# Pre-normalised relational graph layer with feed-forward block and residual

A Trainium2 kernel in Tile, and a series of changes to it. Each change is traced through the code, then its result is given.

The kernel normalises five 128-row blocks of x, stores the rectified rows in h_dram, and adds the self product to z. Edges sorted by destination are cut into 21 windows (20 of 30 nodes and 9 tiles, one of 25 nodes and 8 tiles); each tile is gathered from h_dram on GpSimd, scaled by its weights, and summed into PSUM by one-hot matmuls per relation and node. A build-time list driven by `now`, `landed` and `run_until` interleaves those tiles with self products, weight sums, relation products, layer norms and the feed-forward steps, and TensorE and SP keep that program order. SBUF, PSUM and DRAM tiles carry the data, and the framework derives every wait from the traced reads and writes. Edges that overflow their windows are counted in n_out, and a `tc.If` block then restores z from z_kept and recomputes every block.

## The reference

~~~python
import numpy as np
import jax
import jax.numpy as jnp
def _softmax(x, axis=-1):
    return jax.nn.softmax(x, axis=axis)
def _gelu(x):
    return jax.nn.gelu(x, approximate=True)
def _silu(x):
    return jax.nn.silu(x)
def _sigmoid(x):
    return jax.nn.sigmoid(x)
def _layernorm(x, axis=-1, eps=1e-05):
    m = jnp.mean(x, axis=axis, keepdims=True)
    v = jnp.var(x, axis=axis, keepdims=True)
    return (x - m) / jnp.sqrt(v + eps)
def _scatter_add(tgt, idx, src, axis=0):
    return tgt.at[idx].add(src)
def _segment_sum(src, seg, n):
    return jax.ops.segment_sum(src, seg, n)
kernel_name = 'mk_gnn_preln_d1_gnn_r16_d8cdef'
def setup_inputs(seed: int=0):
    np.random.seed(seed)
    _w = jnp.asarray
    def _rec_inputs():
        import jax
        import jax.numpy as jnp
        _gk = jax.random.key(seed)
        x = -0.0002117 + 1 * jax.random.normal(jax.random.fold_in(_gk, 1), (625, 512), jnp.float32)
        _s = jax.random.randint(jax.random.fold_in(_gk, 2), (10000,), 0, 625, jnp.int32)
        _d = jax.random.randint(jax.random.fold_in(_gk, 3), (10000,), 0, 625, jnp.int32)
        _loop = jnp.arange(625, dtype=jnp.int32)
        src = jnp.concatenate([_s, _d, _loop])
        dst = jnp.concatenate([_d, _s, _loop])
        _o = jnp.argsort(dst, stable=True)
        src = src[_o]
        dst = dst[_o]
        edge_type_4 = jax.random.randint(jax.random.fold_in(_gk, 12), (20625,), 0, 4, jnp.int32)
        edge_weight = jax.random.uniform(jax.random.fold_in(_gk, 13), (20625,), jnp.float32, 0.0, 0.999995)
        return (x, src, dst, edge_type_4, edge_weight)
    x, src, dst, edge_type_4, edge_weight = _rec_inputs()
    def _L0_gnn_setup():
        import jax, jax.numpy as jnp
        import numpy as np
        DIM = 512
        NUM_REL = 4
        N_NODES = 3125
        N_EDGES = 10000
        def _layer_norm(x, g, b, eps=1e-05):
            mu = jnp.mean(x, axis=-1, keepdims=True)
            var = jnp.mean((x - mu) ** 2, axis=-1, keepdims=True)
            return (x - mu) * jax.lax.rsqrt(var + eps) * g + b
        key = jax.random.key(seed)
        ks = jax.random.split(key, 16)
        s = 1.0 / np.sqrt(DIM)
        inp = {'x': jax.random.normal(ks[0], (N_NODES, DIM), jnp.float32), 'edge_index': jax.random.randint(ks[1], (2, N_EDGES), 0, N_NODES, jnp.int32), 'edge_type': jax.random.randint(ks[2], (N_EDGES,), 0, NUM_REL, jnp.int32), 'edge_weight': jax.random.uniform(ks[3], (N_EDGES,), jnp.float32), 'W_self': jax.random.uniform(ks[4], (DIM, DIM), jnp.float32, -s, s), 'b_self': jnp.zeros((DIM,), jnp.float32), 'W_rel': jax.random.uniform(ks[5], (NUM_REL, DIM, DIM), jnp.float32, -s, s), 'b_rel': jnp.zeros((NUM_REL, DIM), jnp.float32), 'ln1_g': jnp.ones((DIM,), jnp.float32), 'ln1_b': jnp.zeros((DIM,), jnp.float32), 'ln2_g': jnp.ones((DIM,), jnp.float32), 'ln2_b': jnp.zeros((DIM,), jnp.float32), 'W_ffn1': jax.random.uniform(ks[6], (DIM, 2 * DIM), jnp.float32, -s, s), 'b_ffn1': jnp.zeros((2 * DIM,), jnp.float32), 'W_ffn2': jax.random.uniform(ks[7], (2 * DIM, DIM), jnp.float32, -1.0 / np.sqrt(2 * DIM), 1.0 / np.sqrt(2 * DIM)), 'b_ffn2': jnp.zeros((DIM,), jnp.float32)}
        return inp
    _L0_gnn_all = _L0_gnn_setup()
    _L0_gnn_in = {k: v for k, v in _L0_gnn_all.items() if k in ('W_self', 'b_self', 'W_rel', 'b_rel', 'ln1_g', 'ln1_b', 'ln2_g', 'ln2_b', 'W_ffn1', 'b_ffn1', 'W_ffn2', 'b_ffn2')}
    del _L0_gnn_all
    return {'x': x, 'src': src, 'dst': dst, 'edge_type_4': edge_type_4, 'edge_weight': edge_weight, 'L0_gnn_W_self': _L0_gnn_in['W_self'], 'L0_gnn_b_self': _L0_gnn_in['b_self'], 'L0_gnn_W_rel': _L0_gnn_in['W_rel'], 'L0_gnn_b_rel': _L0_gnn_in['b_rel'], 'L0_gnn_ln1_g': _L0_gnn_in['ln1_g'], 'L0_gnn_ln1_b': _L0_gnn_in['ln1_b'], 'L0_gnn_ln2_g': _L0_gnn_in['ln2_g'], 'L0_gnn_ln2_b': _L0_gnn_in['ln2_b'], 'L0_gnn_W_ffn1': _L0_gnn_in['W_ffn1'], 'L0_gnn_b_ffn1': _L0_gnn_in['b_ffn1'], 'L0_gnn_W_ffn2': _L0_gnn_in['W_ffn2'], 'L0_gnn_b_ffn2': _L0_gnn_in['b_ffn2']}
def reference(x, src, dst, edge_type_4, edge_weight, L0_gnn_W_self, L0_gnn_b_self, L0_gnn_W_rel, L0_gnn_b_rel, L0_gnn_ln1_g, L0_gnn_ln1_b, L0_gnn_ln2_g, L0_gnn_ln2_b, L0_gnn_W_ffn1, L0_gnn_b_ffn1, L0_gnn_W_ffn2, L0_gnn_b_ffn2):
    import jax
    import jax.numpy as jnp
    def _L0_gnn_ref(x, edge_index, edge_type, edge_weight, W_self, b_self, W_rel, b_rel, ln1_g, ln1_b, ln2_g, ln2_b, W_ffn1, b_ffn1, W_ffn2, b_ffn2):
        import jax, jax.numpy as jnp
        import numpy as np
        DIM = 512
        NUM_REL = 4
        N_NODES = 3125
        N_EDGES = 10000
        def _layer_norm(x, g, b, eps=1e-05):
            mu = jnp.mean(x, axis=-1, keepdims=True)
            var = jnp.mean((x - mu) ** 2, axis=-1, keepdims=True)
            return (x - mu) * jax.lax.rsqrt(var + eps) * g + b
        n = x.shape[0]
        src, dst = (edge_index[0], edge_index[1])
        xs = x[src]
        total_msg = jnp.zeros_like(xs)
        for r in range(NUM_REL):
            w_r = jnp.where(edge_type == r, edge_weight, 0.0)
            total_msg = total_msg + (xs @ W_rel[r] + b_rel[r]) * w_r[:, None]
        agg = jax.ops.segment_sum(total_msg, dst, num_segments=n)
        deg = jax.ops.segment_sum(edge_weight, dst, num_segments=n)
        agg = agg / jnp.maximum(deg, 1.0)[:, None]
        h = x @ W_self + b_self + agg
        x1 = _layer_norm(x + h, ln1_g, ln1_b)
        ffn = jax.nn.gelu(x1 @ W_ffn1 + b_ffn1, approximate=False) @ W_ffn2 + b_ffn2
        out = _layer_norm(x1 + ffn, ln2_g, ln2_b)
        return out
    edge_index = jnp.stack([src, dst])
    h = jnp.maximum(_layernorm(x, axis=-1), 0.0)
    x = x + _L0_gnn_ref(h, edge_index, edge_type_4, edge_weight, L0_gnn_W_self, L0_gnn_b_self, L0_gnn_W_rel, L0_gnn_b_rel, L0_gnn_ln1_g, L0_gnn_ln1_b, L0_gnn_ln2_g, L0_gnn_ln2_b, L0_gnn_W_ffn1, L0_gnn_b_ffn1, L0_gnn_W_ffn2, L0_gnn_b_ffn2)
    return x
_drawn_inputs = setup_inputs
def setup_inputs(seed=0):
    import zlib
    import numpy as np
    out = dict(_drawn_inputs(seed))
    spreads = {'L0_gnn_b_self': (0.0, 0.1),
     'L0_gnn_b_rel': (0.0, 0.1),
     'L0_gnn_ln1_g': (1.0, 0.2),
     'L0_gnn_ln1_b': (0.0, 0.1),
     'L0_gnn_ln2_g': (1.0, 0.2),
     'L0_gnn_ln2_b': (0.0, 0.1),
     'L0_gnn_b_ffn1': (0.0, 0.417),
     'L0_gnn_b_ffn2': (0.0, 0.1)}
    factors = {}
    for name, (base, spread) in spreads.items():
        noise = np.random.default_rng([zlib.crc32(name.encode()), seed]).standard_normal(out[name].shape)
        drawn = base * np.exp(spread * noise) if base else spread * noise
        out[name] = jnp.asarray(drawn.astype(out[name].dtype))
    for name, factor in factors.items():
        out[name] = (out[name] * factor).astype(out[name].dtype)
    return out
~~~

## The kernel

This version passes the check below.

~~~python
from contextlib import ExitStack
import math
import concourse.bass as bass
import concourse.tile as tile
from concourse import mybir
from concourse.masks import make_identity
from concourse._compat import with_exitstack
F32 = mybir.dt.float32
F32R = mybir.dt.float32r
I32 = mybir.dt.int32
BF16 = mybir.dt.bfloat16
AF = mybir.ActivationFunctionType
ALU = mybir.AluOpType
P = 128
def group_tiles(n_nodes, n_free, nodes):
    q = nodes / n_nodes
    return math.ceil((nodes + n_free * q + 5.0 * math.sqrt(n_free * q * (1.0 - q)) + 1.0) / P)
@with_exitstack
def gnn_layer(ctx, tc, x, edges, w_self, w_rel, w_ffn1, w_ffn2, rows_in, bf1_in, out, n_edges):
    nc = tc.nc
    N, D = out.shape
    R = w_rel.shape[0]
    F = w_ffn1.shape[1]
    NT = -(-n_edges // P)
    NB = -(-N // P)
    NP = NB * P
    OFF = NP - N
    KD = D // P
    KF = F // P
    EPS = 1e-5
    GN = 30
    NG = -(-N // GN)
    GK = R * GN
    tiles = [group_tiles(N, n_edges - N, min(GN, N - g * GN)) for g in range(NG)]
    GT = tiles[0]
    t0 = [sum(tiles[:g]) for g in range(NG + 1)]
    T = t0[-1]
    FAR = 4096.0
    PE, DVE, ACT, SP = (mybir.EngineType.PE, mybir.EngineType.DVE, mybir.EngineType.Activation,
                        mybir.EngineType.SP)
    const = ctx.enter_context(tc.tile_pool(name="const", bufs=1))
    work = ctx.enter_context(tc.tile_pool(name="work", bufs=2))
    edge = ctx.enter_context(tc.tile_pool(name="edge", bufs=3))
    dram = ctx.enter_context(tc.tile_pool(name="dram", bufs=1, space=bass.MemoryType.DRAM))
    ps = ctx.enter_context(tc.tile_pool(name="ps", bufs=4, space=bass.MemoryType.PSUM))
    ps_acc = ctx.enter_context(tc.tile_pool(name="ps_acc", bufs=2, space=bass.MemoryType.PSUM))
    ps_agg = ctx.enter_context(tc.tile_pool(name="ps_agg", bufs=1, space=bass.MemoryType.PSUM))
    ps_one = ctx.enter_context(tc.tile_pool(name="ps_one", bufs=1, space=bass.MemoryType.PSUM))
    early_stack = ctx.enter_context(ExitStack())
    early = early_stack.enter_context(tc.tile_pool(name="early", bufs=1))
    xs = const.tile([P, NB, D], F32, name="xs")
    ed = const.tile([P, NT, 4], I32, name="ed")
    eg = const.tile([P, NG * GT, 4], I32, name="eg")
    wr_sb = const.tile([P, R, KD, D], F32, name="wr_sb")
    brel = const.tile([R + 1, D], F32, name="brel")
    rows = const.tile([P, 5 * D], F32, name="rows")
    ws_sb = early.tile([P, KD, D], F32, name="ws_sb")
    bf1 = const.tile([P, KF], F32, name="bf1")
    w1_sb = const.tile([P, KD, F], F32, name="w1_sb")
    def load_x(b0, b1):
        nc.sync.dma_start(xs[:, b0:b1, :], x[b0 * P:b1 * P, :].rearrange("(b p) d -> p b d", p=P))
    def load_rows(to, n0, n1):
        nc.sync.dma_start(to, bass.AP(tensor=rows_in.tensor, offset=rows_in.offset + n0,
                                      ap=[[0, P], [1, n1 - n0]]))
    def load_group(g, e0):
        nc.sync.dma_start(
            eg[:, t0[g]:t0[g + 1], :].rearrange("p t c -> p (t c)"),
            edges[bass.ds(e0, tiles[g] * P), :].rearrange("(p t) c -> p (t c)", p=P))
    load_x(0, 1)
    load_x(1, 3)
    load_x(3, NB)
    nc.sync.dma_start(ed, edges[0:NT * P, :].rearrange("(p t) c -> p t c", p=P))
    load_group(0, 0)
    nc.sync.dma_start(ws_sb, w_self.rearrange("(k p) n -> p k n", p=P))
    nc.sync.dma_start(brel, rows_in[:, 0:(R + 1) * D].rearrange("o (r d) -> (o r) d", r=R + 1))
    nc.sync.dma_start(bf1, bf1_in)
    g1_bc, b1_bc, g2_bc, b2_bc, bf2_bc = (rows[:, i * D:(i + 1) * D] for i in range(5))
    ident = const.tile([P, P], F32, name="ident")
    make_identity(nc, ident)
    ones = const.tile([P, 1], F32, name="ones")
    nc.vector.memset(ones, 1.0)
    half = const.tile([P, 1], F32, name="half")
    nc.vector.memset(half, -0.5)
    rs_col = const.tile([P, 1], F32, name="rs_col")
    nc.vector.memset(rs_col, -8192.0)
    key_row = const.tile([P, P], F32, name="key_row")
    nc.gpsimd.iota(key_row, pattern=[[1, P]], base=0, channel_multiplier=0,
                   allow_small_or_imprecise_dtypes=True)
    base_row = const.tile([P, NG * GT], F32, name="base_row")
    nc.gpsimd.iota(base_row, pattern=[[GN, NG], [0, GT]], base=0, channel_multiplier=0,
                   allow_small_or_imprecise_dtypes=True)
    def variance(in_, name):
        st = work.tile([P, 6], F32, tag="bn", name=f"st_{name}")
        nc.vector.bn_stats(st, in_)
        mv = work.tile([P, 2], F32, tag="mv", name=f"mv_{name}", bufs=6)
        nc.vector.bn_aggr(mv, st)
        t = work.tile([P, 3], F32, tag="rs", name=f"rs_{name}", bufs=6)
        nc.vector.tensor_scalar(t[:, 0:1], mv[:, 1:2], EPS, None, op0=ALU.add)
        return mv[:, 0:1], t
    RS = -8192.0
    def rsqrt_scaled(t):
        v, y, a = (t[:, j:j + 1] for j in range(3))
        nc.vector.tensor_scalar(y.bitcast(I32), v.bitcast(I32), 1, None, op0=ALU.logical_shift_right)
        nc.vector.tensor_scalar(y.bitcast(I32), y.bitcast(I32), -1.0, float(0x5F3759DF),
                                op0=ALU.mult, op1=ALU.add)
        for three in (3.0, 12.0, 768.0):
            nc.vector.scalar_tensor_tensor(a, y, v, y, op0=ALU.mult, op1=ALU.mult)
            nc.vector.scalar_tensor_tensor(y, a, three, y, op0=ALU.subtract, op1=ALU.mult)
        return y
    def rsqrt_pow(t, scale):
        v, y = t[:, 0:1], t[:, 1:2]
        nc.gpsimd.tensor_tensor(y, v, half, op=ALU.pow)
        if scale:
            nc.gpsimd.tensor_tensor(y, y, rs_col, op=ALU.mult)
        return y
    def transposed(dest, in_, name):
        p = ps.tile([P, KD, P], F32, tag="ps", name=f"tp_{name}")
        for k in range(KD):
            nc.tensor.transpose(p[:, k, :], in_[:, k * P:(k + 1) * P], ident)
        nc.scalar.copy(dest, p)
    def store_block(to, i, rows_):
        if i > 0:
            nc.sync.dma_start(to[i * P - OFF:(i + 1) * P - OFF, :], rows_)
            return
        whole = (P - OFF) // 16 * 16
        nc.sync.dma_start(to[0:whole, :], rows_[OFF:OFF + whole])
        nc.sync.dma_start(to[whole:P - OFF, :], rows_[OFF + whole:])
    z = const.tile([P, NB, D], F32, name="z")
    hT = early.tile([P, KD, NP], F32, name="hT")
    h_dram = dram.tile([N, D], F32, name="h_dram")
    z_kept = dram.tile([NP, D], F32, name="z_kept")
    def pre_norm(i, mean, t):
        rstd = rsqrt_pow(t, False)
        nb_ = work.tile([P, 1], F32, tag="nb", name=f"nb_{i}", bufs=4)
        nc.vector.tensor_scalar(nb_, mean, rstd, -1.0, op0=ALU.mult, op1=ALU.mult)
        nc.scalar.activation(z[:, i, :], xs[:, i, :], AF.Relu, bias=nb_, scale=rstd)
        store_block(h_dram, i, z[:, i, :])
    def self_part(i):
        p = ps.tile([P, D], F32, tag="ps", name=f"pz_{i}")
        for k in range(KD):
            nc.tensor.matmul(p, hT[:, k, i * P:(i + 1) * P], ws_sb[:, k, :],
                             start=(k == 0), stop=(k == KD - 1))
        nc.vector.tensor_add(z[:, i, :], p, z[:, i, :])
    begin = const.tile([1, NG], I32, name="begin")
    def count_below():
        dst = early.tile([P, NT], F32, name="dst")
        nc.vector.tensor_copy(dst, ed[:, :, 1])
        lt = early.tile([P, NG, NT], BF16, name="lt")
        limits = base_row.rearrange("p (g t) -> p g t", t=GT)[:, :, 0:1]
        nc.vector.tensor_tensor(lt, dst.unsqueeze(1).to_broadcast([P, NG, NT]),
                                limits.to_broadcast([P, NG, NT]), op=ALU.is_lt)
        cnt = early.tile([P, NG], F32, name="cnt")
        nc.vector.reduce_sum(cnt, lt, axis=mybir.AxisListType.X)
        return cnt
    def begins(cnt):
        p = ps.tile([P, D], F32, tag="ps", name="pbegin")
        nc.tensor.matmul(p[0:1, :NG], ones, cnt, start=True, stop=True)
        nc.vector.tensor_copy(begin, p[0:1, :NG])
    loaded = 1
    def load_later(t, ms):
        nonlocal loaded
        def after_tile(to, from_):
            nc.vector.tensor_copy(to[:, 0:1], ms[:, 0:1])
            nc.sync.dma_start(to, from_)
        if t in LOADS_WR:
            r = LOADS_WR.index(t)
            for k in range(KD):
                after_tile(wr_sb[:, r, k, :], w_rel[r, k * P:(k + 1) * P, :])
        if t in LOADS_G:
            i = LOADS_G.index(t)
            loaded = min(NG, i * 4 + 5)
            for g in range(i * 4 + 1, loaded):
                load_group(g, nc.sync.value_load(begin[0:1, g:g + 1], min_val=0, max_val=n_edges))
        if t in LOADS_W1:
            k = LOADS_W1.index(t)
            after_tile(w1_sb[:, k, :], w_ffn1[k * P:(k + 1) * P, :])
        if t in LOADS_W2:
            f = LOADS_W2.index(t) * 2
            for f_ in (f, f + 1):
                after_tile(w2_sb[:, f_, :], w_ffn2[f_ * P:(f_ + 1) * P, :])
    LOADS_G = [-1, 6, 12, 18, 24]
    LOADS_WR = [5, 12, 19, 26]
    LOADS_W1 = [38, 42, 46, 50]
    LOADS_W2 = [53, 56, 59, 62]
    fl = const.tile([P, 2, NG * GT], F32, name="fl")
    key = const.tile([P, NG * GT], F32, name="key")
    bad = const.tile([P, NG * GT], F32, name="bad")
    wgt = eg[:, :, 3].bitcast(F32)
    def edge_columns(ga, gb):
        s = slice(t0[ga], t0[gb])
        d0, typ = fl[:, 0, s], fl[:, 1, s]
        nc.vector.tensor_copy(fl[:, :, s], eg[:, s, 1:3].rearrange("p t c -> p c t"))
        nc.vector.tensor_sub(d0, d0, base_row[:, s])
        nc.vector.tensor_scalar(bad[:, s], d0, 0.0, None, op0=ALU.is_lt)
        nc.vector.scalar_tensor_tensor(bad[:, s], d0, GN - 0.5, bad[:, s], op0=ALU.is_gt, op1=ALU.add)
        nc.vector.scalar_tensor_tensor(key[:, s], typ, float(GN), d0, op0=ALU.mult, op1=ALU.add)
        nc.vector.scalar_tensor_tensor(key[:, s], bad[:, s], FAR, key[:, s], op0=ALU.mult, op1=ALU.add)
    n_out = const.tile([1, 1], I32, name="n_out")
    def count_outside():
        cnt = const.tile([P, 1], F32, name="n_bad")
        nc.vector.reduce_sum(cnt, bad[:, :T], axis=mybir.AxisListType.X)
        p = ps.tile([P, D], F32, tag="ps", name="pcnt")
        nc.tensor.matmul(p[0:1, 0:1], ones, cnt, start=True, stop=True)
        nc.vector.tensor_scalar(n_out, p[0:1, 0:1], -float(T * P - n_edges), None, op0=ALU.add)
    Q = R + 2
    rdeg = const.tile([P, NB], F32, name="rdeg")
    wsT = const.tile([R + 1, NP], F32, name="wsT")
    NS = (NG + 1) * GN
    sums_dram = dram.tile([Q, NS], F32, name="sums_dram")
    def weight_hots(ga, gb):
        a, b = t0[ga], t0[gb]
        n = b - a
        d0, typ, w = fl[:, 0, a:b], fl[:, 1, a:b], wgt[:, a:b]
        oc = early.tile([P, n, GN], BF16, tag="oc", name=f"oc_{ga}", bufs=2)
        nc.vector.tensor_tensor(oc, d0.unsqueeze(2).to_broadcast([P, n, GN]),
                                key_row[:, :GN].unsqueeze(1).to_broadcast([P, n, GN]), op=ALU.is_equal)
        w3 = early.tile([P, n, 3], BF16, tag="w3", name=f"w3_{ga}")
        rest = early.tile([P, n], F32, tag="rest", name=f"rest_{ga}")
        nc.vector.tensor_copy(w3[:, :, 0], w)
        nc.vector.tensor_sub(rest, w, w3[:, :, 0])
        nc.vector.tensor_copy(w3[:, :, 1], rest)
        nc.vector.tensor_sub(w3[:, :, 2], rest, w3[:, :, 1])
        th = early.tile([P, n, R], BF16, tag="th", name=f"th_{ga}")
        nc.vector.tensor_tensor(th, typ.unsqueeze(2).to_broadcast([P, n, R]),
                                key_row[:, :R].unsqueeze(1).to_broadcast([P, n, R]), op=ALU.is_equal)
        wt = early.tile([P, n, 3, R], BF16, tag="wt", name=f"wt_{ga}", bufs=2)
        nc.vector.tensor_tensor(wt, w3.unsqueeze(3).to_broadcast([P, n, 3, R]),
                                th.unsqueeze(2).to_broadcast([P, n, 3, R]), op=ALU.mult)
        return ga, gb, oc, wt
    def weight_sums(pw, ga, gb, oc, wt):
        for g in range(ga, gb):
            for t in range(t0[g], t0[g + 1]):
                nc.tensor.matmul(pw[:GN, g * 3 * R:(g + 1) * 3 * R], oc[:, t - t0[ga], :],
                                 wt[:, t - t0[ga]].rearrange("p q r -> p (q r)"),
                                 start=(t == t0[g]), stop=(t == t0[g + 1] - 1))
    def weight_end(pw):
        w3 = early.tile([GN, NG, 3, R], F32, name="w3_all")
        nc.vector.tensor_copy(w3, pw[:GN, :NG * 3 * R].rearrange("c (g q r) -> c g q r", q=3, r=R))
        dg = early.tile([GN, Q, NG + 1], F32, name="dg")
        nc.vector.memset(dg, 0.0)
        ws, deg = dg[:, 0:R, 1:], dg[:, R, 1:]
        nc.vector.tensor_add(w3[:, :, 1, :], w3[:, :, 1, :], w3[:, :, 2, :])
        nc.vector.tensor_add(ws, w3[:, :, 0, :].rearrange("c g r -> c r g"),
                             w3[:, :, 1, :].rearrange("c g r -> c r g"))
        nc.vector.reduce_sum(deg, ws.rearrange("c r g -> c g r"), axis=mybir.AxisListType.X)
        nc.vector.tensor_scalar(dg[:, R, :], dg[:, R, :], 1.0, None, op0=ALU.max)
        nc.vector.reciprocal(dg[:, R + 1, :], dg[:, R, :])
        nc.sync.dma_start(sums_dram.rearrange("q (g c) -> c q g", c=GN), dg)
        nc.sync.dma_start(wsT, sums_dram[0:R + 1, GN - OFF:GN - OFF + NP])
        nc.sync.dma_start(rdeg, sums_dram[R + 1, GN - OFF:GN - OFF + NP].rearrange("(b p) -> p b", p=P))
    def bias_part(b, wsT_b):
        p = ps.tile([P, D], F32, tag="ps", name=f"pb_{b}")
        nc.tensor.matmul(p, wsT_b, brel, start=True, stop=True)
        nc.vector.scalar_tensor_tensor(z[:, b, :], p, rdeg[:, b:b + 1], z[:, b, :], op0=ALU.mult, op1=ALU.add)
    def first_norm(b, agg, pool_pow=False):
        zi = z[:, b, :]
        nc.vector.scalar_tensor_tensor(zi, agg, rdeg[:, b:b + 1], zi, op0=ALU.mult, op1=ALU.add)
        mean, t = variance(zi, f"z{b}")
        a = work.tile([P, D], F32, tag="hn", name=f"za_{b}")
        nc.vector.scalar_tensor_tensor(a, zi, mean, g1_bc, op0=ALU.subtract, op1=ALU.mult)
        rstd = rsqrt_pow(t, True) if pool_pow else rsqrt_scaled(t)
        x1 = work.tile([P, D], F32, tag="x1", name=f"x1_{b}")
        nc.vector.scalar_tensor_tensor(x1, a, rstd, b1_bc, op0=ALU.mult, op1=ALU.add)
        nc.vector.tensor_add(zi, x1, bf2_bc)
        return x1
    def feed_forward(i, x1T, w2_sb, late, pool_pow=False):
        gT = late.tile([P, KF, P], F32, tag="gT", name=f"gT_{i}")
        po = []
        def up(f):
            pu = ps.tile([P, D], F32, tag="ps", name=f"pu_{i}_{f}")
            for k in range(KD):
                nc.tensor.matmul(pu[:, :P], w1_sb[:, k, f * P:(f + 1) * P], x1T[:, k, :],
                                 start=(k == 0), stop=(k == KD - 1))
            nc.scalar.activation(gT[:, f, :], pu[:, :P], AF.Gelu, bias=bf1[:, f:f + 1])
        def down(f):
            if f == 0:
                po.append(ps.tile([P, D], F32, tag="ps", name=f"po_{i}"))
            for f_ in (f, f + 1):
                nc.tensor.matmul(po[0], gT[:, f_, :], w2_sb[:, f_, :],
                                 start=(f_ == 0), stop=(f_ == KF - 1))
            if f + 2 < KF:
                return
            y = late.tile([P, D], F32, tag="y", name=f"y_{i}", bufs=2)
            nc.vector.tensor_add(y, po[0], z[:, i, :])
            mean, t = variance(y, f"y{i}")
            a = work.tile([P, D], F32, tag="hn", name=f"ya_{i}")
            nc.vector.scalar_tensor_tensor(a, y, mean, g2_bc, op0=ALU.subtract, op1=ALU.mult)
            rstd = rsqrt_pow(t, True) if pool_pow else rsqrt_scaled(t)
            o = late.tile([P, D], F32, tag="o", name=f"o_{i}", bufs=2)
            nc.vector.scalar_tensor_tensor(o, a, rstd, xs[:, i, :], op0=ALU.mult, op1=ALU.add)
            store_block(out, i, o)
        return ([lambda f=f: up(f) for f in range(KF)] + [lambda f=f: down(f) for f in range(0, KF, 2)])
    yT, acc, ohs, agg = {}, {}, {}, {}
    G = (GT + 1) // 2
    MS = 12
    DIRECT = 36
    def group_of(n):
        return (n - OFF) // GN
    def yT_of(b):
        if b not in yT:
            yT[b] = edge.tile([P, KD, R, P], F32, tag="yT", name=f"yT_{b}", bufs=2)
            if b == 0:
                nc.gpsimd.memset(yT[b][:, :, :, :OFF], 0.0)
        return yT[b]
    def edge_tile(g, t):
        at = t - t0[g]
        ms = edge.tile([P, D], F32, tag="ms", name=f"ms_{t}", bufs=MS)
        nc.gpsimd.indirect_dma_start(out=ms, out_offset=None, in_=h_dram[:, :],
                                     in_offset=bass.IndirectOffsetOnAxis(ap=eg[:, t, 0:1], axis=0))
        w = wgt[:, t:t + 1]
        whole = t < DIRECT and t % 2 == 1
        hi = edge.tile([P, D], F32 if whole else F32R, tag="hi", name=f"hi_{t}")
        nc.scalar.activation(hi, ms, AF.Copy, scale=w)
        parts = [hi]
        if not whole:
            lo = edge.tile([P, D], F32R, tag="lo", name=f"lo_{t}")
            nc.vector.scalar_tensor_tensor(lo, ms, w, hi.bitcast(F32), op0=ALU.mult, op1=ALU.subtract)
            parts.append(lo)
        if at % G == 0:
            n = min(G, tiles[g] - at)
            ohs[g] = edge.tile([P, G, GK], F32R, tag="oh", name=f"oh_{t}", bufs=4)
            nc.vector.tensor_tensor(ohs[g][:, :n, :], key[:, t:t + n].unsqueeze(2).to_broadcast([P, n, GK]),
                                    key_row[:, :GK].unsqueeze(1).to_broadcast([P, n, GK]), op=ALU.is_equal)
        if at == 0:
            acc[g] = ps_acc.tile([P, D], F32, tag="acc", name=f"acc{g}")
        oh = ohs[g][:, at % G, :]
        for part in parts:
            nc.tensor.matmul(acc[g][:GK, :], oh.bitcast(F32) if whole else oh, part,
                             start=(at == 0 and part is hi), stop=(at == tiles[g] - 1 and part is parts[-1]))
        load_later(t, ms)
        if at == tiles[g] - 1:
            y = edge.tile([P, D], F32, tag="ysum", name=f"ysum_{g}", bufs=2)
            nc.scalar.copy(y[:GK], acc[g][:GK, :])
            return y
    def turn(g, y):
        p = ps.tile([P, KD, GK], F32, tag="ps", name=f"py_{g}")
        for k in range(KD):
            nc.tensor.transpose(p[:, k, :], y[:GK, k * P:(k + 1) * P], ident[:GK, :GK])
        p4 = p.rearrange("p k (r c) -> p k r c", r=R)
        n0 = OFF + g * GN
        n1 = min(n0 + GN, NP)
        for b in range(n0 // P, (n1 - 1) // P + 1):
            a0, a1 = max(n0, b * P), min(n1, (b + 1) * P)
            nc.scalar.copy(yT_of(b)[:, :, :, a0 - b * P:a1 - b * P], p4[:, :, :, a0 - n0:a1 - n0])
    def through_w(b, i):
        if i == 0:
            agg[b] = ps_agg.tile([P, D], F32, tag="agg", name=f"agg{b}")
        for q in (2 * i, 2 * i + 1):
            nc.tensor.matmul(agg[b], yT[b][:, q % KD, q // KD, :], wr_sb[:, q // KD, q % KD, :],
                             start=(q == 0), stop=(q == R * KD - 1))
    late = w2_sb = None
    pw = ps_one.tile([P, D], F32, tag="one", name="pw")
    def begin_late():
        nonlocal late, w2_sb
        early_stack.close()
        late = ctx.enter_context(tc.tile_pool(name="late", bufs=1))
        w2_sb = late.tile([P, KF, D], F32, name="w2_sb")
        load_rows(rows, (R + 1) * D, (R + 6) * D)
    with tc.manual_schedule(engines={PE, DVE, ACT, SP}):
        stats = variance(xs[:, 0, :], "x0")
        for i in range(NB):
            pre_norm(i, *stats)
            if i + 1 < NB:
                stats = variance(xs[:, i + 1, :], f"x{i + 1}")
            if i > 0:
                transposed(hT[:, :, (i - 1) * P:i * P], z[:, i - 1, :], f"h{i - 1}")
        transposed(hT[:, :, (NB - 1) * P:], z[:, NB - 1, :], f"h{NB - 1}")
        edge_columns(0, 1)
        cnt = count_below()
    now = 10.0
    waiting = []
    entered = 0
    def at(ready, rank, cost, step):
        nonlocal entered
        waiting.append((ready, rank, entered, cost, step))
        entered += 1
    def run_until(t):
        nonlocal now
        while waiting:
            ripe = [v for v in waiting if v[0] <= now]
            if now >= t and t < 1e8:
                return
            if not ripe:
                now = min(t, min(v[0] for v in waiting))
                if now >= t:
                    return
                continue
            v = min(ripe, key=lambda v: v[1:3])
            waiting.remove(v)
            now += v[3]
            v[4]()
    def chain(ready, rank, steps):
        (cost, after, step), rest = steps[0], steps[1:]
        def go():
            step()
            if rest:
                chain(now + after, rank, rest)
        at(ready, rank, cost, go)
    def block_steps(b):
        box = {}
        last = b == NB - 1
        def norm():
            box["x1"] = first_norm(b, agg[b], pool_pow=last)
        def turn_x1():
            x1T = late.tile([P, KD, P], F32, tag="x1T", name=f"x1T_{b}", bufs=2)
            transposed(x1T, box["x1"], f"x1_{b}")
            nc.vector.tensor_add(xs[:, b, :], xs[:, b, :], b2_bc)
            box["ff"] = feed_forward(b, x1T, w2_sb, late, pool_pow=last)
        return ([(1.75, 0.0, lambda i=i: through_w(b, i)) for i in range(R * KD // 2)]
                + [(0.0, 12.0 if not last else 7.0, norm), (0.7, 1.5, turn_x1)]
                + [(0.9, 0.0 if s < KF - 1 else 1.0, lambda s=s: box["ff"][s]()) for s in range(KF)]
                + [(1.75, 0.0, lambda s=s: box["ff"][KF + s]()) for s in range(KF // 2)])
    with tc.manual_schedule(engines={PE, SP}):
        cut = [0, 5, 10, 15, NG]
        hots = []
        columns = 1
        def columns_until(g):
            nonlocal columns
            while columns <= g:
                to = min(loaded, 2 * columns + 1)
                assert to > columns
                edge_columns(columns, to)
                columns = to
        def hot(i):
            columns_until(cut[i + 1] - 1)
            hots.append(weight_hots(cut[i], cut[i + 1]))
        def weights_done():
            weight_end(pw)
            count_outside()
            begin_late()
            for i in range(NB):
                nc.sync.dma_start(z_kept[i * P:(i + 1) * P, :], z[:, i, :])
            for g_bc in (g1_bc, g2_bc):
                nc.vector.tensor_scalar(g_bc, g_bc, 1.0 / RS, None, op0=ALU.mult)
            for b in range(NB):
                at(now + 8.0, 0, 0.9, lambda b=b: bias_part(b, wsT[:, b * P:(b + 1) * P]))
        for i in range(2):
            self_part(i)
        begins(cnt)
        load_later(-1, None)
        now = 22.0
        chain(now, 3, [(3.5, 0.0, lambda i=i: self_part(i)) for i in range(2, NB)])
        for i in range(4):
            at(29.0 + 10.0 * i, 0, 0.0, lambda i=i: hot(i))
            at(36.0 + 10.0 * i, 0, 0.04 * (t0[cut[i + 1]] - t0[cut[i]]), lambda: weight_sums(pw, *hots.pop(0)))
        at(36.0 + 10.0 * 3, 1, 0.0, weights_done)
        landed = 20.0
        for g in range(NG):
            for t in range(t0[g], t0[g + 1]):
                columns_until(min(NG - 1, g + (t - t0[g] > GT // 2)))
                run_until(landed)
                y = edge_tile(g, t)
                now = max(now, landed) + (0.9 if t < DIRECT and t % 2 else 0.45)
                landed = max(landed + 1.3, now - 0.45 + 1.3 - (MS - 3) * 1.3)
                if y is not None:
                    at(now + 1.6, 0, 0.8, lambda g=g, y=y: turn(g, y))
                    for b in range(NB):
                        if group_of((b + 1) * P - 1) == g:
                            chain(now + 5.0, 1, block_steps(b))
        run_until(1e9)
    some_out = nc.values_load(n_out[0:1, 0:1], min_val=0, max_val=2 * P * NT)
    with tc.If(some_out > 0):
        for b in range(NB):
            ext = [edge.tile([P, D], F32, tag="ms", name=f"ext_{b}_{r}", bufs=MS) for r in range(R)]
            ext_w = const.tile([P, R + 1], F32, name=f"ext_w{b}")
            for r in range(R):
                nc.vector.memset(ext[r], 0.0)
            nc.vector.memset(ext_w, 0.0)
            nc.sync.dma_start(z[:, b, :], z_kept[b * P:(b + 1) * P, :])
            with tc.For_i(0, NT, 1) as j:
                gi = const.tile([P, 4], I32, tag="gi", name=f"gi{b}")
                nc.vector.tensor_copy(gi, ed[:, bass.ds(j, 1), :].rearrange("p t c -> p (t c)"))
                gf = const.tile([P, 2], F32, tag="gf", name=f"gf{b}")
                nc.vector.tensor_copy(gf, gi[:, 1:3])
                nc.vector.tensor_scalar(gf[:, 0:1], gf[:, 0:1], float(OFF - b * P), None, op0=ALU.add)
                gm = work.tile([P, D], F32, tag="hn", name=f"gm{b}")
                nc.gpsimd.indirect_dma_start(
                    out=gm, out_offset=None, in_=h_dram[:, :],
                    in_offset=bass.IndirectOffsetOnAxis(ap=gi[:, 0:1], axis=0))
                for r in range(R):
                    gw = const.tile([P, 1], F32, tag="gw", name=f"gw{b}_{r}")
                    nc.vector.tensor_scalar(gw, gf[:, 1:2], float(r), gi[:, 3:4].bitcast(F32),
                                            op0=ALU.is_equal, op1=ALU.mult)
                    go = const.tile([P, P], F32, tag="go", name=f"go{b}_{r}")
                    nc.vector.tensor_scalar(go, key_row, gf[:, 0:1], gw, op0=ALU.is_equal, op1=ALU.mult)
                    pg = ps_one.tile([P, D], F32, tag="one", name=f"pg{b}_{r}")
                    nc.tensor.matmul(pg, go, gm, start=True, stop=True)
                    nc.vector.tensor_add(ext[r], ext[r], pg)
                    pn = ps.tile([P, D], F32, tag="ps", name=f"pn{b}_{r}")
                    nc.tensor.matmul(pn[:, 0:1], go, ones, start=True, stop=True)
                    nc.vector.tensor_add(ext_w[:, r:r + 1], ext_w[:, r:r + 1], pn[:, 0:1])
            deg = ext_w[:, R:R + 1]
            nc.vector.reduce_sum(deg, ext_w[:, 0:R], axis=mybir.AxisListType.X)
            nc.vector.tensor_scalar(deg, deg, 1.0, None, op0=ALU.max)
            nc.vector.reciprocal(rdeg[:, b:b + 1], deg)
            pt = ps.tile([P, D], F32, tag="ps", name=f"pt{b}")
            nc.tensor.transpose(pt[:R + 1, :P], ext_w, ident)
            nc.vector.tensor_copy(wsT[:, b * P:(b + 1) * P], pt[:R + 1, :P])
            bias_part(b, wsT[:, b * P:(b + 1) * P])
            yT[b] = edge.tile([P, KD, R, P], F32, tag="yT", name=f"yT_{b}_again", bufs=2)
            for r in range(R):
                transposed(yT[b][:, :, r, :], ext[r], f"ext_{b}_{r}")
            for i in range(R * KD // 2):
                through_w(b, i)
            x1 = first_norm(b, agg[b])
            x1T = late.tile([P, KD, P], F32, tag="x1T", name=f"x1T_{b}_again", bufs=2)
            transposed(x1T, x1, f"x1_{b}_again")
            for step in feed_forward(b, x1T, w2_sb, late):
                step()
_WS = ["L0_gnn_W_self", "L0_gnn_W_rel", "L0_gnn_W_ffn1", "L0_gnn_W_ffn2"]
_ROWS = ["L0_gnn_b_rel", "L0_gnn_b_self", "L0_gnn_ln1_g", "L0_gnn_ln1_b", "L0_gnn_ln2_g",
         "L0_gnn_ln2_b", "L0_gnn_b_ffn2"]
_OUTS = [((625, 512), "float32")]
def kernel(**inputs):
    import numpy as _np
    import concourse.bacc as _bacc
    from concourse.bass_utils import run_bass_kernel_spmd as _run
    nc = _bacc.Bacc("TRN2", target_bir_lowering=False, num_devices=1)
    a = {k: _np.ascontiguousarray(v) for k, v in inputs.items()}
    n_nodes = a["x"].shape[0]
    n_edges = a["src"].shape[0]
    edges = _np.stack([a["src"], a["dst"], a["edge_type_4"], a["edge_weight"].view(_np.int32)], axis=1)
    none = _np.array([[0, 4000, 0, 0]], _np.int32)
    edges = _np.concatenate([edges, _np.repeat(none, 16 * P, axis=0)])
    x = _np.concatenate([_np.zeros((-n_nodes % P, a["x"].shape[1]), a["x"].dtype), a["x"]])
    rows = _np.concatenate([a[k].reshape(-1) for k in _ROWS])[None]
    bf1 = _np.ascontiguousarray(a["L0_gnn_b_ffn1"].reshape(-1, P).T)
    arrays, args = {}, []
    for name, v in [("x", x), ("edges", edges), *((k, a[k]) for k in _WS), ("rows", rows), ("bf1", bf1)]:
        arrays[f"in_{name}_dram"] = v
        args.append(nc.dram_tensor(f"in_{name}_dram", v.shape, mybir.dt.from_np(v.dtype), kind="ExternalInput").ap())
    for i, (shape, dtype) in enumerate(_OUTS):
        dt = mybir.dt.from_np(_np.dtype(dtype))
        args.append(nc.dram_tensor(f"out_{i}_dram", shape, dt, kind="ExternalOutput").ap())
    with tile.TileContext(nc) as tc:
        gnn_layer(tc, *args, n_edges)
    r = _run(nc, [arrays], core_ids=[0])
    return r.results[0]["out_0_dram"]
~~~

## The check

Each version is built for the chip and then run in the instruction-level simulator with its race detector on. The run must end, and the outputs must be finite and agree with the reference within bounds. A version can fail by a data race (a PSUM bank conflict among them), a semaphore race, a deadlock, NaN or inf, wrong values, a read of memory that it has not written, or a refusal by the build. The simulator fills memory that was never written with NaN and refuses most reads of bytes that still belong to an earlier tile. Tile gives a tile its slot at its first write; tiles of one tag take their slots in the order in which the code first writes them, while other ready work may be reordered; a deadlock over slots is found when the kernel is built.

## Change 1, to the kernel above

~~~diff
--- before.py
+++ after.py
@@ -141,6 +141,7 @@
             nc.tensor.matmul(p, hT[:, k, i * P:(i + 1) * P], ws_sb[:, k, :],
                              start=(k == 0), stop=(k == KD - 1))
         nc.vector.tensor_add(z[:, i, :], p, z[:, i, :])
+        nc.sync.dma_start(z_kept[i * P:(i + 1) * P, :], z[:, i, :])
     begin = const.tile([1, NG], I32, name="begin")
     def count_below():
         dst = early.tile([P, NT], F32, name="dst")
@@ -179,9 +180,9 @@
             for f_ in (f, f + 1):
                 after_tile(w2_sb[:, f_, :], w_ffn2[f_ * P:(f_ + 1) * P, :])
     LOADS_G = [-1, 6, 12, 18, 24]
-    LOADS_WR = [5, 12, 19, 26]
-    LOADS_W1 = [38, 42, 46, 50]
-    LOADS_W2 = [53, 56, 59, 62]
+    LOADS_WR = [3, 9, 15, 21]
+    LOADS_W1 = [27, 30, 33, 36]
+    LOADS_W2 = [45, 48, 51, 54]
     fl = const.tile([P, 2, NG * GT], F32, name="fl")
     key = const.tile([P, NG * GT], F32, name="key")
     bad = const.tile([P, NG * GT], F32, name="bad")
~~~

The change adds a store of z[:, i, :] into z_kept at the end of self_part, keeping the store in weights_done, and moves LOADS_WR, LOADS_W1 and LOADS_W2 to earlier edge tiles. Two things are to be checked: whether begin_late has created w2_sb before load_later reaches tile 45, and whether both stores leave z_kept holding z as it stands after self_part and before bias_part.

`w2_sb` is created in `begin_late`, called by `weights_done`, whose step has ready time 66.0 and rank 1. `run_until(landed)` precedes every `edge_tile`, with `landed` equal to 20 + 1.3t. Before tile 36 the last `weight_sums` runs. Before tile 39 `now` is 69.87 against 70.7; `turn(3)` costs 0.8, and `weights_done` follows at 70.67. So `w2_sb` exists when `load_later` reaches tile 45. The readers also come late enough: `wr_sb` is complete at tile 21, before block 0's first product at 71.4, and that block's feed-forward steps start no earlier than 99.6, while `landed` before tile 54 is 90.2.

`self_part(0)` and `self_part(1)` precede the tile loop; blocks 2, 3 and 4 run before tiles 3, 9 and 19. Each new store follows its block's `tensor_add`. The loop in `weights_done` stores the same rows before tile 39, and the next writer of `z`, `bias_part`, is queued there at `now + 8.0`. Both stores therefore read the same `z`, and the load inside `tc.If` follows both.

Verdict: it passes the check.

Result: the version passed the check.

## Change 2, to the kernel above

~~~diff
--- before.py
+++ after.py
@@ -74,6 +74,9 @@
     nc.sync.dma_start(ws_sb, w_self.rearrange("(k p) n -> p k n", p=P))
     nc.sync.dma_start(brel, rows_in[:, 0:(R + 1) * D].rearrange("o (r d) -> (o r) d", r=R + 1))
     nc.sync.dma_start(bf1, bf1_in)
+    def later_loads():
+        load_rows(rows, (R + 1) * D, (R + 6) * D)
+        nc.sync.dma_start(w1_sb, w_ffn1.rearrange("(k p) f -> p k f", p=P))
     g1_bc, b1_bc, g2_bc, b2_bc, bf2_bc = (rows[:, i * D:(i + 1) * D] for i in range(5))
     ident = const.tile([P, P], F32, name="ident")
     make_identity(nc, ident)
@@ -156,32 +159,12 @@
         p = ps.tile([P, D], F32, tag="ps", name="pbegin")
         nc.tensor.matmul(p[0:1, :NG], ones, cnt, start=True, stop=True)
         nc.vector.tensor_copy(begin, p[0:1, :NG])
-    loaded = 1
-    def load_later(t, ms):
-        nonlocal loaded
-        def after_tile(to, from_):
-            nc.vector.tensor_copy(to[:, 0:1], ms[:, 0:1])
-            nc.sync.dma_start(to, from_)
-        if t in LOADS_WR:
-            r = LOADS_WR.index(t)
-            for k in range(KD):
-                after_tile(wr_sb[:, r, k, :], w_rel[r, k * P:(k + 1) * P, :])
-        if t in LOADS_G:
-            i = LOADS_G.index(t)
-            loaded = min(NG, i * 4 + 5)
-            for g in range(i * 4 + 1, loaded):
-                load_group(g, nc.sync.value_load(begin[0:1, g:g + 1], min_val=0, max_val=n_edges))
-        if t in LOADS_W1:
-            k = LOADS_W1.index(t)
-            after_tile(w1_sb[:, k, :], w_ffn1[k * P:(k + 1) * P, :])
-        if t in LOADS_W2:
-            f = LOADS_W2.index(t) * 2
-            for f_ in (f, f + 1):
-                after_tile(w2_sb[:, f_, :], w_ffn2[f_ * P:(f_ + 1) * P, :])
-    LOADS_G = [-1, 6, 12, 18, 24]
-    LOADS_WR = [5, 12, 19, 26]
-    LOADS_W1 = [38, 42, 46, 50]
-    LOADS_W2 = [53, 56, 59, 62]
+    def load_groups():
+        for g in range(1, NG):
+            load_group(g, nc.sync.value_load(begin[0:1, g:g + 1], min_val=0, max_val=n_edges))
+            if g % 3 == 2 and 0 < g // 3 <= R:
+                r = g // 3 - 1
+                nc.sync.dma_start(wr_sb[:, r], w_rel[r].rearrange("(k p) n -> p k n", p=P))
     fl = const.tile([P, 2, NG * GT], F32, name="fl")
     key = const.tile([P, NG * GT], F32, name="key")
     bad = const.tile([P, NG * GT], F32, name="bad")
@@ -327,7 +310,6 @@
         for part in parts:
             nc.tensor.matmul(acc[g][:GK, :], oh.bitcast(F32) if whole else oh, part,
                              start=(at == 0 and part is hi), stop=(at == tiles[g] - 1 and part is parts[-1]))
-        load_later(t, ms)
         if at == tiles[g] - 1:
             y = edge.tile([P, D], F32, tag="ysum", name=f"ysum_{g}", bufs=2)
             nc.scalar.copy(y[:GK], acc[g][:GK, :])
@@ -355,7 +337,7 @@
         early_stack.close()
         late = ctx.enter_context(tc.tile_pool(name="late", bufs=1))
         w2_sb = late.tile([P, KF, D], F32, name="w2_sb")
-        load_rows(rows, (R + 1) * D, (R + 6) * D)
+        nc.sync.dma_start(w2_sb, w_ffn2.rearrange("(k p) n -> p k n", p=P))
     with tc.manual_schedule(engines={PE, DVE, ACT, SP}):
         stats = variance(xs[:, 0, :], "x0")
         for i in range(NB):
@@ -417,8 +399,7 @@
         def columns_until(g):
             nonlocal columns
             while columns <= g:
-                to = min(loaded, 2 * columns + 1)
-                assert to > columns
+                to = min(NG, 2 * columns + 1)
                 edge_columns(columns, to)
                 columns = to
         def hot(i):
@@ -428,8 +409,6 @@
             weight_end(pw)
             count_outside()
             begin_late()
-            for i in range(NB):
-                nc.sync.dma_start(z_kept[i * P:(i + 1) * P, :], z[:, i, :])
             for g_bc in (g1_bc, g2_bc):
                 nc.vector.tensor_scalar(g_bc, g_bc, 1.0 / RS, None, op0=ALU.mult)
             for b in range(NB):
@@ -437,7 +416,8 @@
         for i in range(2):
             self_part(i)
         begins(cnt)
-        load_later(-1, None)
+        load_groups()
+        later_loads()
         now = 22.0
         chain(now, 3, [(3.5, 0.0, lambda i=i: self_part(i)) for i in range(2, NB)])
         for i in range(4):
~~~

The change replaces load_later's staged loads with load_groups, later_loads and a whole w2_sb load in begin_late, drops the loaded bound, and removes the z_kept stores from weights_done. Two things are to be checked: whether the z_kept rows read inside tc.If are written earlier in the kernel, and whether every eg slice is loaded before edge_columns and edge_tile read it.

The diff takes out the stores into `z_kept`, so the load under `tc.If(some_out > 0)` has no writer in front of it, and `n_out` decides. `begin` holds, per group, the count of edges with a smaller destination; the edges are sorted, so each window starts at its group's first edge. `bad` then sums to `T * P` less the covered edges, and `n_out` is the overflow. A full group has 30 self loops and a binomial share of 20000 uniform endpoints, mean 960, deviation 30.2. Its 9 * 128 = 1152 places overflow only above 1122 endpoints, 5.4 deviations out; the last window has 1024 places for a mean of 825. The drawn edges fit, so the block is not entered.

`load_group(0, 0)` precedes `edge_columns(0, 1)`. `load_groups()` issues groups 1 to 20 before the first `edge_tile`, so `columns_until` stepping 1, 3, 7, 15, 21 finds columns 0 to 187 traced as written. Groups 5, 8, 11 and 14 bring `wr_sb`, `later_loads()` brings `rows` and `w1_sb`, and `begin_late` loads `w2_sb`, each ahead of its readers.

Verdict: it passes the check.

Result: the version passed the check.

## Change 3, on top of change 1

~~~diff
--- before.py
+++ after.py
@@ -141,7 +141,6 @@
             nc.tensor.matmul(p, hT[:, k, i * P:(i + 1) * P], ws_sb[:, k, :],
                              start=(k == 0), stop=(k == KD - 1))
         nc.vector.tensor_add(z[:, i, :], p, z[:, i, :])
-        nc.sync.dma_start(z_kept[i * P:(i + 1) * P, :], z[:, i, :])
     begin = const.tile([1, NG], I32, name="begin")
     def count_below():
         dst = early.tile([P, NT], F32, name="dst")
~~~

The change removes the store of z[:, i, :] into z_kept from self_part, leaving the loop of stores in weights_done and the earlier weight-load tiles. Two things are to be checked: whether the loop in weights_done stores every block of z after its self_part and before its bias_part, and whether w2_sb exists when load_later reaches the first tile in LOADS_W2.

The loop in `weights_done` covers `i` from 0 to 4, rows 0 to 639 of `z_kept`. `self_part(0)` and `self_part(1)` are issued before the tile loop; the rank 3 chain runs blocks 2, 3 and 4 before tiles 3, 9 and 19. `weights_done` is ready at 66.0 and is taken before tile 39, at `now` = 70.67. All five `tensor_add` writes precede it, so each store waits for its block's sum. Its last lines queue `bias_part` at `now + 8.0`, that is 78.67, and the update of `z` there is held behind the store that reads the same bytes. Every block is kept in the required state.

`LOADS_W2` is `[45, 48, 51, 54]`. The same `weights_done` call runs `begin_late`, which assigns `w2_sb` six tiles before 45, so `after_tile` gets a real tile. The matmuls on `w2_sb` belong to `feed_forward`; block 0 starts at 71.4 and needs 14.0 of products, 12.0 after `norm` and 2.2 for `turn_x1`, so they come after 99.6, while `landed` is 90.2 before tile 54. The loads are traced first.

Verdict: it passes the check.

Result: the version passed the check.

## Change 4, to the kernel above

~~~diff
--- before.py
+++ after.py
@@ -428,8 +428,6 @@
             weight_end(pw)
             count_outside()
             begin_late()
-            for i in range(NB):
-                nc.sync.dma_start(z_kept[i * P:(i + 1) * P, :], z[:, i, :])
             for g_bc in (g1_bc, g2_bc):
                 nc.vector.tensor_scalar(g_bc, g_bc, 1.0 / RS, None, op0=ALU.mult)
             for b in range(NB):
~~~

The change removes from weights_done the loop that stores each z[:, i, :] into z_kept. Two things are to be checked: whether each z_kept row that the tc.If block loads has been written by an earlier instruction, and whether the z that the tc.If block restores is the value from after self_part and before bias_part and first_norm.

`z_kept` is now touched by one transfer, `nc.sync.dma_start(z[:, b, :], z_kept[b * P:(b + 1) * P, :])`, which stands inside `tc.If(some_out > 0)`. The register comes from `n_out`, set in `count_outside` to the sum of `bad[:, :T]` less 188 * 128 - 20625 = 3439. Windows start at `begin[g]`, the first edge of each group, so a group that fits leaves exactly its unused places marked bad, and `n_out` equals the number of edges beyond their windows. `group_tiles` sizes a window for the mean plus five deviations: 990 edges and a deviation of 30.2 give 1142, rounded up to 1152 places. The drawn destinations stay within that, `n_out` is 0, and the unwritten rows are not read.

The restored value matters only on that path. On the path taken, `z[:, b, :]` itself carries the result: all five `self_part` sums are issued by tile 19, `weights_done` queues `bias_part` before tile 39, and `first_norm` follows block 0's products. These read and write SBUF `z` in traced order, and the removed stores only read it, so the output keeps its values.

Verdict: it passes the check.

Result: the version passed the check.

## Change 5, on top of change 2

~~~diff
--- before.py
+++ after.py
@@ -144,6 +144,7 @@
             nc.tensor.matmul(p, hT[:, k, i * P:(i + 1) * P], ws_sb[:, k, :],
                              start=(k == 0), stop=(k == KD - 1))
         nc.vector.tensor_add(z[:, i, :], p, z[:, i, :])
+        nc.sync.dma_start(z_kept[i * P:(i + 1) * P, :], z[:, i, :])
     begin = const.tile([1, NG], I32, name="begin")
     def count_below():
         dst = early.tile([P, NT], F32, name="dst")
@@ -409,6 +410,8 @@
             weight_end(pw)
             count_outside()
             begin_late()
+            for i in range(NB):
+                nc.sync.dma_start(z_kept[i * P:(i + 1) * P, :], z[:, i, :])
             for g_bc in (g1_bc, g2_bc):
                 nc.vector.tensor_scalar(g_bc, g_bc, 1.0 / RS, None, op0=ALU.mult)
             for b in range(NB):
~~~

The change stores z[:, i, :] into z_kept at the end of self_part and again, for all blocks, in weights_done after begin_late. Two things are to be checked: whether every z_kept row is written before the tc.If block reads it, and whether both stores of a block take z after its self_part and before bias_part changes it.

`z_kept` has `NP` = 640 rows, and each store covers `P` = 128 of them. `self_part` is called for blocks 0 and 1 directly and for 2, 3 and 4 through the chain, before tiles 3, 9 and 19, so its stores cover all 640 rows. `weights_done` is taken before tile 39 and covers them again. The `tc.If` block is traced after `run_until(1e9)` has emptied the list, so its load of each block follows two complete writes.

Inside `self_part` the store is the line after `nc.vector.tensor_add(z[:, i, :], p, z[:, i, :])` and depends on that sum. The loop in `weights_done` comes after all five sums, and the same function then queues `bias_part`, the next writer of `z`, at `now + 8.0`; that write is held behind both reads. The Trainium skill's page "DMA: Bandwidth & Descriptors" says issue order on a queue does not order two DMAs and that a completion wait does; the tracked write-after-write dependence on `z_kept` supplies that wait. Both stores read the same `z`, so the rows end with the intended values.

Verdict: it passes the check.

Result: the version passed the check.
